# A change to a kernel

A Trainium2 kernel in Tile for eight cores. Each change is traced through the code before it is run; then its result is given, and at the end why.

## The inputs

From the reference program:

~~~python
kernel_name = 'mk_seq_preln_d1_jaxref_r8_c1e600'
_drawn_inputs = setup_float32
def setup_float32(seed: int=0):
    np.random.seed(seed)
    _w = jnp.asarray
    def _L0_attn_setup():
        import jax, jax.numpy as jnp
        import numpy as np
        import math
        N_HEADS = 16
        def _rope_tables(seq_len, head_dim):
            pos = jnp.arange(seq_len, dtype=jnp.float32)
            freqs = jnp.exp(jnp.arange(0, head_dim, 2, dtype=jnp.float32) * (-math.log(10000.0) / head_dim))
            angles = pos[:, None] * freqs[None, :]
            cos_emb = jnp.zeros((seq_len, head_dim), jnp.float32).at[:, 0::2].set(jnp.cos(angles))
            sin_emb = jnp.zeros((seq_len, head_dim), jnp.float32).at[:, 1::2].set(jnp.sin(angles))
            return (cos_emb, sin_emb)
        key = jax.random.key(0)
        ks = jax.random.split(key, 5)
        B, S, D = (2, 256, 128)
        scale = 1.0 / math.sqrt(D)
        return {'x': jax.random.normal(ks[0], (B, S, D), jnp.float32), 'Wq': jax.random.normal(ks[1], (D, D), jnp.float32) * scale, 'Wk': jax.random.normal(ks[2], (D, D), jnp.float32) * scale, 'Wv': jax.random.normal(ks[3], (D, D), jnp.float32) * scale, 'Wo': jax.random.normal(ks[4], (D, D), jnp.float32) * scale}
    _L0_attn_in = _L0_attn_setup()
    def _L0_ffn_setup():
        import jax, jax.numpy as jnp
        import numpy as np
        B, S, H, F, E = (4, 256, 128, 512, 8)
        key = jax.random.key(0)
        ks = jax.random.split(key, 8)
        s = 1.0 / np.sqrt(H)
        sf = 1.0 / np.sqrt(F)
        return {'x': jax.random.normal(ks[0], (B, S, H), jnp.float32), 'wr': jax.random.uniform(ks[1], (H, E), jnp.float32, -s, s), 'br': jax.random.uniform(ks[2], (E,), jnp.float32, -s, s), 'w1': jax.random.uniform(ks[3], (E, H, F), jnp.float32, -s, s), 'b1': jax.random.uniform(ks[4], (E, F), jnp.float32, -s, s), 'w2': jax.random.uniform(ks[5], (E, F, H), jnp.float32, -sf, sf), 'b2': jax.random.uniform(ks[6], (E, H), jnp.float32, -sf, sf)}
    _L0_ffn_in = _L0_ffn_setup()
    _d = {'L0_attn_x': _L0_attn_in['x'], 'L0_attn_Wq': _L0_attn_in['Wq'], 'L0_attn_Wk': _L0_attn_in['Wk'], 'L0_attn_Wv': _L0_attn_in['Wv'], 'L0_attn_Wo': _L0_attn_in['Wo'], 'L0_ffn_wr': _L0_ffn_in['wr'], 'L0_ffn_br': _L0_ffn_in['br'], 'L0_ffn_w1': _L0_ffn_in['w1'], 'L0_ffn_b1': _L0_ffn_in['b1'], 'L0_ffn_w2': _L0_ffn_in['w2'], 'L0_ffn_b2': _L0_ffn_in['b2']}
    _x0 = _d['L0_attn_x']
    _d['L0_attn_x'] = jax.random.normal(jax.random.fold_in(jax.random.key(0), 1), (4, 1024, 128), dtype=_x0.dtype)
    del _x0
    return _d
def setup_float32(seed=0):
    import zlib
    import numpy as np
    out = dict(_drawn_inputs(seed))
    spreads = {}
    factors = {'L0_ffn_b1': 3.119}
    for name, (base, spread) in spreads.items():
        noise = np.random.default_rng([zlib.crc32(name.encode()), seed]).standard_normal(out[name].shape)
        drawn = base * np.exp(spread * noise) if base else spread * noise
        out[name] = jnp.asarray(drawn.astype(out[name].dtype))
    for name, factor in factors.items():
        out[name] = (out[name] * factor).astype(out[name].dtype)
    return out
def setup_inputs():
    return {k: jnp.asarray(v).astype(jnp.bfloat16) for k, v in setup_float32(0).items()}
~~~

## The kernel

This version passes the check below.

~~~python
import math
import ml_dtypes
import numpy as np
import concourse.bass as bass
from concourse import mybir
DT = mybir.dt
A = mybir.AluOpType
AF = mybir.ActivationFunctionType
AX = mybir.AxisListType.X
ENG = mybir.EngineType
BF, F32, F16 = DT.bfloat16, DT.float32, DT.float16
S, D, H, HD, E, F = 1024, 128, 16, 8, 8, 512
EPS = 1e-5
NT = 4
P = "L0_attn_"
G = "L0_ffn_"
def input_shard_spec():
    return {P + "x": (("core_a", "core_b"), None, None)}
def _tables():
    pos = np.arange(S, dtype=np.float64)
    fr = np.exp(np.arange(0, HD, 2, dtype=np.float64) * (-math.log(10000.0) / HD))
    ang = pos[:, None] * fr[None, :]
    t = np.zeros((2, 128, 512), np.float64)
    for half in range(2):
        for q in range(NT):
            tok = half * 512 + np.arange(128) * NT + q
            cols = q * 128 + np.arange(128)
            for j in range(4):
                for i in range(4):
                    t[half, 32 * j + 2 * i, cols] = np.cos(ang[tok, i])
                    t[half, 32 * j + 2 * i + 1, cols] = -np.sin(ang[tok, i])
                t[half, 32 * j + 8, cols] = 1.0
    sel = np.zeros((128, 512), np.float32)
    for h in range(H):
        g, j = divmod(h, 4)
        for r in range(8):
            sel[h * 8 + 2 * (r // 2), g * 128 + 32 * j + r] = 1.0
    ident = np.eye(128, dtype=np.float32)
    cb = np.concatenate([sel, ident], 1).astype(ml_dtypes.bfloat16)
    bcol = np.zeros((128, 1), np.float32)
    for j in range(4):
        bcol[32 * j + 8] = 1.0
    iota = np.tile(np.arange(8, dtype=np.float32)[None], (128, 1))
    cf = np.concatenate([bcol, iota, ident], 1).astype(np.float32)
    return t.astype(np.float16), cb, cf
def kernel(tc, ins, outs):
    nc = tc.nc
    tab_np, cb_np, cf_np = _tables()
    tab_d = nc.inline_tensor(tab_np, name="rope_tab")
    cb_d = nc.inline_tensor(cb_np, name="const_bf")
    cf_d = nc.inline_tensor(cf_np, name="const_f32")
    x_d = ins[P + "x"]
    out = outs[0]
    V = nc.vector
    with (
        tc.sbuf_pool(name="keep", bufs=1) as kp,
        tc.sbuf_pool(name="work", bufs=2) as wp,
        tc.sbuf_pool(name="pexp", bufs=4) as ep,
        tc.psum_pool(name="psc", bufs=2) as psc,
        tc.psum_pool(name="ppv", bufs=1) as ppv,
        tc.psum_pool(name="pms", bufs=1) as pms,
    ):
        msb = pms.tile([128, 2, 256], F32, name="msb")
        turn = [0]
        def ms(shape, dt):
            turn[0] ^= 1
            ap = msb[: shape[0], turn[0], :]
            if dt == BF:
                ap = ap.bitcast(BF)
            n = int(np.prod(shape[1:]))
            ap = ap[:, :n]
            if len(shape) == 3:
                ap = ap.rearrange("p (a b) -> p a b", b=shape[2])
            return ap
        half = nc.sync.partition_id() % 2
        xo = kp.tile([128, 8, 128], BF, name="xo")
        tab = kp.tile([128, 2, 512], F16, name="tab")
        cb = kp.tile([128, 640], BF, name="cb")
        cf = kp.tile([128, 137], F32, name="cf")
        wqk = kp.tile([128, 2, 128], BF, name="wqk")
        wvo = kp.tile([128, 2, 128], BF, name="wvo")
        w1 = kp.tile([128, E, F], BF, name="w1")
        w2 = kp.tile([128, 4, E, 128], BF, name="w2")
        wr = kp.tile([128, E], BF, name="wr")
        br = kp.tile([1, E], BF, name="br")
        b1 = kp.tile([E, F], BF, name="b1")
        b2 = kp.tile([E, 128], BF, name="b2")
        xr = x_d[0].rearrange("(h p q) d -> h p q d", h=2, q=NT)
        hs = [half, 1 - half]
        sel, ident = cb[:, 0:512], cb[:, 512:640]
        bcol, iota8, identf = cf[:, 0:1], cf[:, 1:9], cf[:, 9:137]
        with tc.manual_schedule(engines={ENG.SP}):
            for s in range(2):
                nc.sync.dma_start(out=xo[:, 4 * s : 4 * s + 4, :], in_=xr[bass.ds(hs[s], 1)].squeeze(0))
            for s in range(2):
                nc.sync.dma_start(out=tab[:, s, :], in_=tab_d[bass.ds(hs[s], 1)].squeeze(0))
            nc.sync.dma_start(out=cf[:], in_=cf_d[:, :])
            nc.sync.dma_start(out=wvo[:, 1, :], in_=ins[P + "Wo"][:, :])
            nc.sync.dma_start(out=wr[:], in_=ins[G + "wr"][:, :])
            nc.sync.dma_start(out=br[:], in_=ins[G + "br"][:].unsqueeze(0))
            nc.sync.dma_start(out=b1[:], in_=ins[G + "b1"][:, :])
            nc.sync.dma_start(out=b2[:], in_=ins[G + "b2"][:, :])
            nc.sync.dma_start(out=w1[:], in_=ins[G + "w1"][:, :, :].rearrange("e h f -> h e f"))
            w2r = ins[G + "w2"][:, :, :].rearrange("e (c f) h -> c f e h", c=4)
            for c in range(4):
                nc.sync.dma_start(out=w2[:, c], in_=w2r[c])
        epsc = kp.tile([128, 1], F32, name="epsc")
        nc.gpsimd.memset(epsc[:], EPS)
        scr = kp.tile([128, 1], F32, name="scr")
        vsp = kp.tile([128, 8, H, 9], BF, name="vsp")
        nc.gpsimd.memset(vsp[:], 1.0)
        mhalf = kp.tile([128, 4], F32, name="mhalf")
        nc.gpsimd.memset(mhalf[:], -0.5)
        ones_f = kp.tile([1, 128], F32, name="ones_f")
        nc.gpsimd.memset(ones_f[:], 1.0)
        xnT = kp.tile([128, 8, 128], BF, name="xnT")
        xnTf = xnT[:].rearrange("p q t -> p (q t)")
        ksp = kp.tile([128, 4, 1024], BF, name="ksp")
        qsp = kp.tile([128, 4, 512], BF, name="qsp")
        wts = kp.tile([128, 2, 512], BF, name="wts")
        wvoT = kp.tile([128, 2, 128], BF, name="wvoT")
        wrf = kp.tile([128, E], F32, name="wrf")
        brf = kp.tile([1, E], F32, name="brf")
        def rope(m, g, src, s, c0, n):
            if m == 0:
                V.tensor_tensor(qsp[:, g, c0 : c0 + n], src, tab[:, 0, c0 : c0 + n], A.mult)
            else:
                V.scalar_tensor_tensor(
                    ksp[:, g, s * 512 + c0 : s * 512 + c0 + n], src, bcol, tab[:, s, c0 : c0 + n], A.add, A.mult
                )
        def proj(m, g, dst, s, c0, n):
            nc.tensor.matmul(
                dst,
                lhsT=wts[:, m, g * 128 : g * 128 + 128],
                rhs=xnTf[:, s * 512 + c0 : s * 512 + c0 + n],
                start=True,
                stop=True,
            )
        with tc.manual_schedule(engines={ENG.PE, ENG.Activation}):
            nc.scalar.dma_start(out=wqk[:, 0, :], in_=ins[P + "Wq"][:, :])
            nc.scalar.dma_start(out=cb[:], in_=cb_d[:, :])
            nc.scalar.dma_start(out=wqk[:, 1, :], in_=ins[P + "Wk"][:, :])
            nc.scalar.dma_start(out=wvo[:, 0, :], in_=ins[P + "Wv"][:, :])
            nc.scalar.activation(scr[:], epsc[:], AF.Sqrt)
            pw = psc.tile([128, 3, 512], F32, name="sc")
            for m in range(2):
                nc.tensor.matmul(pw[:, m, :], lhsT=wqk[:, m, :], rhs=sel, start=True, stop=True)
                nc.scalar.activation(wts[:, m, :], pw[:, m, :], AF.Copy)
            nc.tensor.matmul(pw[:, 2, 0:128], lhsT=wvo[:, 0, :], rhs=ident, start=True, stop=True)
            st = kp.tile([128, 8, 6], F32, name="st")
            m2 = kp.tile([128, 8], F32, name="m2")
            d2 = kp.tile([128, 8], F32, name="d2")
            v2 = kp.tile([128, 8], F32, name="v2")
            rs = kp.tile([128, 8], F32, name="rs")
            nb = kp.tile([128, 4], F32, name="nb")
            xn = kp.tile([128, 8, 128], BF, name="xn")
            def stats(s):
                r = slice(4 * s, 4 * s + 4)
                for q in range(4):
                    V.bn_stats(st[:, 4 * s + q, :], xo[:, 4 * s + q, :])
                V.tensor_tensor(d2[:, r], st[:, r, 1], st[:, r, 4], A.subtract)
                V.tensor_tensor(v2[:, r], st[:, r, 2], st[:, r, 5], A.add)
                V.tensor_tensor(d2[:, r], d2[:, r], d2[:, r], A.mult)
                V.scalar_tensor_tensor(v2[:, r], d2[:, r], 32.0, v2[:, r], A.mult, A.add)
                V.tensor_tensor(m2[:, r], st[:, r, 1], st[:, r, 4], A.add)
                V.tensor_scalar(m2[:, r], m2[:, r], 0.5, None, A.mult)
            def norm(q, eng):
                eng.tensor_scalar(xn[:, q, :], xo[:, q, :], m2[:, q : q + 1], rs[:, q : q + 1], A.subtract, A.mult)
            stats(0)
            sd = kp.tile([128, 4], F32, name="sd")
            nc.scalar.activation(sd[:], v2[:, 0:4], AF.Sqrt, scale=1.0 / 128, bias=epsc[:])
            nc.scalar.activation(scr[:], epsc[:], AF.Exp)
            V.reciprocal(rs[:, 0:4], sd[:])
            pt = ms([128, 4, 128], BF)
            for q in range(4):
                norm(q, V)
                nc.tensor.transpose(pt[:, q, :], xn[:, q, :], ident)
            V.tensor_copy(xnT[:, 0:2, :], pt[:, 0:2, :])
            nc.scalar.activation(xnT[:, 2:4, :], pt[:, 2:4, :], AF.Copy)
            pj = psc.tile([128, 3, 512], F32, name="sc")
            proj(0, 0, pj[:, 1, 0:128], 0, 0, 128)
            proj(1, 0, pj[:, 0, :], 0, 0, 512)
            proj(0, 1, pj[:, 1, 128:256], 0, 0, 128)
            proj(1, 1, pj[:, 2, :], 0, 0, 512)
            rope(0, 0, pj[:, 1, 0:128], 0, 0, 128)
            rope(1, 0, pj[:, 0, :], 0, 0, 512)
            rope(0, 1, pj[:, 1, 128:256], 0, 0, 128)
            rope(1, 1, pj[:, 2, :], 0, 0, 512)
            nc.scalar.activation(wvoT[:, 0, :], pw[:, 2, 0:128], AF.Copy)
            def pre_steps():
                stats(1)
                ve = wp.tile([128, 4], F32, name="ve4")
                V.tensor_scalar(ve[:], v2[:, 4:8], 1.0 / 128, EPS, A.mult, A.add)
                nc.gpsimd.tensor_tensor(rs[:, 4:8], ve[:], mhalf[:], A.pow)
                def vproj(s):
                    for hh in range(2):
                        pp = ms([128, 2, 128], F32)
                        for q in range(2):
                            k = 4 * s + 2 * hh + q
                            nc.tensor.matmul(pp[:, q, :], lhsT=xnT[:, k, :], rhs=wvoT[:, 0, :], start=True, stop=True)
                        V.tensor_copy(
                            vsp[:, 4 * s + 2 * hh : 4 * s + 2 * hh + 2, :, 0:8],
                            pp.rearrange("p q (h r) -> p q h r", r=8),
                        )
                vproj(0)
                for q in range(4, 8):
                    norm(q, V)
                yield
                pt = ms([128, 4, 128], BF)
                for q in range(4):
                    nc.tensor.transpose(pt[:, q, :], xn[:, 4 + q, :], ident)
                V.tensor_copy(xnT[:, 4:8, :], pt)
                for g in range(2):
                    for c in range(2):
                        pp = ms([128, 256], F32)
                        proj(1, g, pp, 1, c * 256, 256)
                        rope(1, g, pp, 1, c * 256, 256)
                yield
                vproj(1)
                yield
                for g in (2, 3):
                    pp = ms([128, 128], F32)
                    proj(0, g, pp, 0, 0, 128)
                    rope(0, g, pp, 0, 0, 128)
                    for s in range(2):
                        for c in range(2):
                            pp = ms([128, 256], F32)
                            proj(1, g, pp, s, c * 256, 256)
                            rope(1, g, pp, s, c * 256, 256)
                        yield
                pp = ms([128, 128], F32)
                nc.tensor.matmul(pp, lhsT=wvo[:, 1, :], rhs=ident, start=True, stop=True)
                V.tensor_copy(wvoT[:, 1, :], pp)
                nc.gpsimd.tensor_copy(wrf[:], wr[:])
                nc.gpsimd.tensor_copy(brf[:], br[:])
                for g in range(4):
                    for c0, n in ((128, 128), (256, 256)):
                        pp = ms([128, n], F32)
                        proj(0, g, pp, 0, c0, n)
                        rope(0, g, pp, 0, c0, n)
                    yield
            pvt = {}
            ctxq = [kp.tile([128, 128], BF, name=f"ctxq{b}") for b in range(4)]
            def qk(grp):
                sc = psc.tile([128, 3, 512], F32, name="sc")
                for a in range(4):
                    for u, (b, g, m, j) in enumerate(grp):
                        kt = 4 * m + a
                        nc.tensor.matmul(
                            sc[:, u, a * 128 : a * 128 + 128],
                            lhsT=ksp[32 * j : 32 * j + 9, g, kt * 128 : kt * 128 + 128],
                            rhs=qsp[32 * j : 32 * j + 9, g, b * 128 : b * 128 + 128],
                            start=True,
                            stop=True,
                        )
                n = len(grp)
                pe = ep.tile([128, 3, 512], BF, name="pe")
                nc.scalar.activation(pe[:, :n, :], sc[:, :n, :], AF.Exp, scale=1.0 / math.sqrt(HD))
                return pe
            def normctx(b, h0, h1):
                n = h1 - h0
                rc = wp.tile([128, n, 1], F32, name="rc")
                V.reciprocal(rc[:], pvt[b][:, h0:h1, 8:9])
                V.tensor_tensor(
                    ctxq[b][:, h0 * 8 : h1 * 8].rearrange("p (j r) -> p j r", r=8),
                    pvt[b][:, h0:h1, 0:8],
                    rc[:].to_broadcast([128, n, 8]),
                    A.mult,
                )
            def pv(grp, pe):
                for u, (b, g, m, j) in enumerate(grp):
                    h = 4 * g + j
                    first = b not in pvt
                    if first:
                        pvt[b] = ppv.tile([128, H, 9], F32, name="pv")
                    for a in range(4):
                        nc.tensor.matmul(
                            pvt[b][:, h, :],
                            lhsT=pe[:, u, a * 128 : a * 128 + 128],
                            rhs=vsp[:, 4 * m + a, h, :],
                            start=first and a == 0,
                            stop=m == 1 and a == 3,
                            skip_group_check=True,
                        )
                    if (g, m, j) == (3, 1, 3):
                        normctx(b, 0 if b < 3 else 12, 16)
                    if b == 3 and (g, m, j) == (2, 1, 3):
                        normctx(b, 0, 12)
            x1s = [kp.tile([128, 128], F32, name=f"x1_{b}") for b in range(4)]
            ohs = [kp.tile([128, E], F32, name=f"oh_{b}") for b in range(4)]
            hst = [kp.tile([128, 4, 128], F32, name=f"hst_{b}") for b in range(3)]
            hT = [kp.tile([128, 4, 128], BF, name=f"hT_{b}") for b in range(4)]
            ob = kp.tile([128, 4, 128], BF, name="ob")
            def ffn1(b):
                last = b == 3
                pt = ms([128, 128], BF)
                nc.tensor.transpose(pt, ctxq[b][:], ident)
                cT = wp.tile([128, 128], BF, name="cT")
                V.tensor_copy(cT[:], pt)
                yield 1
                py = ms([128, 128], F32)
                nc.tensor.matmul(py, lhsT=cT[:], rhs=wvoT[:, 1, :], start=True, stop=True)
                x1 = x1s[b]
                V.tensor_tensor(x1[:], py, xo[:, b, :], A.add)
                st2 = wp.tile([128, 6], F32, name="st2")
                mv = wp.tile([128, 2], F32, name="mv")
                V.bn_stats(st2[:], x1[:])
                V.bn_aggr(mv[:], st2[:])
                ve = wp.tile([128, 1], F32, name="ve")
                V.tensor_scalar(ve[:], mv[:, 1:2], EPS, None, A.add)
                r2 = wp.tile([128, 1], F32, name="r2")
                nc.gpsimd.tensor_tensor(r2[:], ve[:], mhalf[:, 0:1], A.pow)
                xn2 = wp.tile([128, 128], F32, name="xn2")
                V.tensor_scalar(xn2[:], x1[:], mv[:, 0:1], r2[:], A.subtract, A.mult)
                yield 2
                yield 2
                px = ms([128, 128], F32)
                nc.tensor.transpose(px, xn2[:], identf)
                xTf = wp.tile([128, 128], F32, name="xTf")
                V.tensor_copy(xTf[:], px)
                xTb = wp.tile([128, 128], BF, name="xTb")
                nc.gpsimd.tensor_copy(xTb[:], xTf[:])
                yield 1
                pr = ms([128, E], F32)
                nc.tensor.matmul(pr, lhsT=xTf[:], rhs=wrf[:], start=True, stop=False)
                nc.tensor.matmul(pr, lhsT=ones_f[:], rhs=brf[:], start=False, stop=True)
                m8 = wp.tile([128, 8], F32, name="m8")
                i8 = wp.tile([128, 8], DT.uint32, name="i8")
                V.max(m8[:], pr)
                V.max_index(i8[:], m8[:], pr)
                oh = wp.tile([128, E], BF, name="oh")
                V.tensor_scalar(oh[:], iota8, i8[:, 0:1], None, A.is_equal)
                nc.gpsimd.tensor_copy(ohs[b][:], oh[:])
                yield 1
                xm = wp.tile([128, E, 128], BF, name="xm")
                for c in range(2):
                    pm = ms([128, 4, 128], BF)
                    for e in range(4):
                        nc.tensor.transpose(
                            pm[:, e, :], oh[:, 4 * c + e : 4 * c + e + 1].to_broadcast([128, 128]), ident
                        )
                    V.tensor_tensor(
                        xm[:, 4 * c : 4 * c + 4, :], pm, xTb[:].unsqueeze(1).to_broadcast([128, 4, 128]), A.mult
                    )
                    yield 1
                po = ms([E, 128], BF)
                nc.tensor.transpose(po, oh[:], ident)
                ohT = wp.tile([E, 128], BF, name="ohT")
                V.tensor_copy(ohT[:], po)
                yield 1
                pb = ms([128, 128], F32)
                nc.tensor.matmul(pb, lhsT=ohT[:], rhs=b2[:], start=True, stop=True)
                V.tensor_tensor(x1[:], pb, x1[:], A.add)
                for c2 in range(2):
                    ph = ms([128, 2, 128], F32)
                    for c in range(2):
                        fc = 2 * c2 + c
                        for e in range(E):
                            nc.tensor.matmul(
                                ph[:, c, :],
                                lhsT=w1[:, e, fc * 128 : fc * 128 + 128],
                                rhs=xm[:, e, :],
                                start=e == 0,
                                stop=False,
                            )
                            if e in (2, 5):
                                yield 0
                        nc.tensor.matmul(
                            ph[:, c, :], lhsT=b1[:, fc * 128 : fc * 128 + 128], rhs=ohT[:], start=False, stop=True
                        )
                        yield 0
                    if last:
                        nc.scalar.activation(hT[b][:, 2 * c2 : 2 * c2 + 2, :], ph, AF.Gelu)
                    else:
                        V.tensor_copy(hst[b][:, 2 * c2 : 2 * c2 + 2, :], ph)
            def ffn2(b):
                pf = psc.tile([128, 3, 512], F32, name="sc")
                acc = x1s[b][:]
                for eh in range(2):
                    for c in range(4):
                        nc.tensor.matmul(
                            pf[:, eh, :],
                            lhsT=hT[b][:, c, :],
                            rhs=w2[:, c, 4 * eh : 4 * eh + 4, :].rearrange("p e h -> p (e h)"),
                            start=c == 0,
                            stop=c == 3,
                        )
                        yield
                    for e4 in range(4):
                        e = 4 * eh + e4
                        nxt = ob[:, b, :] if e == E - 1 else wp.tile([128, 128], F32, name="acc")[:]
                        V.scalar_tensor_tensor(
                            nxt, pf[:, eh, e4 * 128 : e4 * 128 + 128], ohs[b][:, e : e + 1], acc, A.mult, A.add
                        )
                        acc = nxt
            units = []
            for b in range(4):
                order = [(0, 0), (1, 0), (0, 1), (1, 1), (2, 0), (2, 1), (3, 0), (3, 1)] if b == 0 else [
                    (g, m) for g in range(4) for m in range(2)
                ]
                units += [(b, g, m, j) for g, m in order for j in range(4)]
            groups = [units[i : i + 3] for i in range(0, len(units), 3)]
            pend = [pre_steps()]
            def fill():
                while pend:
                    try:
                        next(pend[0])
                        return
                    except StopIteration:
                        pend.pop(0)
            started = set()
            pes = [qk(groups[0])]
            fill()
            pes.append(qk(groups[1]))
            fill()
            for i, grp in enumerate(groups):
                if i >= 1 and i + 1 < len(groups):
                    pes.append(qk(groups[i + 1]))
                pv(grp, pes[i])
                for b in range(3):
                    if b in pvt and b not in started and (b, 3, 1, 3) in grp:
                        started.add(b)
                        pend.append(ffn1(b))
                fill()
            while pend:
                fill()
            for b in range(3):
                nc.scalar.activation(hT[b][:], hst[b][:], AF.Gelu)
            def f2all():
                for b in range(3):
                    yield from ffn2(b)
            f2 = f2all()
            for k in ffn1(3):
                for _ in range(2 * k):
                    next(f2, None)
            for _ in f2:
                pass
            evA = kp.tile([128, 8, 384], BF, name="evA")
            evB = kp.tile([128, 8, 128], BF, name="evB")
            dst = out[:, :, :].flatten().rearrange("(r p q) -> p r q", r=8, p=128)
            def exchange(ev, src, c0, n):
                with tc.collective(replica_groups=[list(range(8))], shared_outs=[ev[:]], sems=1) as cc:
                    (recv,) = cc.sems
                    inc = cc.remote_dma_broadcast_einops(ev[:], src, remote_sem=recv, repeat="R p f -> S p R f")
                    cc.wait_inc(recv, inc if isinstance(inc, int) else 16, acquire=[ev[:]])
                nc.sync.dma_start(out=dst[:, :, c0 : c0 + n], in_=ev[:])
            exchange(evA, ob[:, 0:3, :].rearrange("p t d -> p (t d)"), 0, 384)
            for _ in ffn2(3):
                pass
            exchange(evB, ob[:, 3, :], 384, 128)
~~~

## The check

Each version is built for the chip and then run in the instruction-level simulator with its race detector on. The run must end, and the outputs must be finite and agree with the reference within bounds. A version can fail by a data race, a semaphore race, a deadlock, NaN or inf, wrong values, a read of memory that it has not written, or a refusal by the build. The simulator fills memory that was never written with NaN and refuses most reads of bytes that still belong to an earlier tile. Tile gives a tile its slot at its first write; tiles of one tag take their slots in the order in which the code first writes them, while other ready work may be reordered; a deadlock over slots is found when the kernel is built.

## Change 1, to the kernel above

~~~diff
--- before.py
+++ after.py
@@ -60,18 +60,17 @@
         tc.psum_pool(name="ppv", bufs=1) as ppv,
         tc.psum_pool(name="pms", bufs=1) as pms,
     ):
-        msb = pms.tile([128, 2, 256], F32, name="msb")
-        turn = [0]
-        def ms(shape, dt):
-            turn[0] ^= 1
-            ap = msb[: shape[0], turn[0], :]
+        msb = pms.tile([128, 512], F32, name="msb")
+        def view(ap, shape, dt):
+            ap = ap[: shape[0], :]
             if dt == BF:
                 ap = ap.bitcast(BF)
-            n = int(np.prod(shape[1:]))
-            ap = ap[:, :n]
+            ap = ap[:, : int(np.prod(shape[1:]))]
             if len(shape) == 3:
                 ap = ap.rearrange("p (a b) -> p a b", b=shape[2])
             return ap
+        def ms(shape, dt):
+            return view(msb[:], shape, dt)
         half = nc.sync.partition_id() % 2
         xo = kp.tile([128, 8, 128], BF, name="xo")
         tab = kp.tile([128, 2, 512], F16, name="tab")
@@ -121,21 +120,6 @@
         wvoT = kp.tile([128, 2, 128], BF, name="wvoT")
         wrf = kp.tile([128, E], F32, name="wrf")
         brf = kp.tile([1, E], F32, name="brf")
-        def rope(m, g, src, s, c0, n):
-            if m == 0:
-                V.tensor_tensor(qsp[:, g, c0 : c0 + n], src, tab[:, 0, c0 : c0 + n], A.mult)
-            else:
-                V.scalar_tensor_tensor(
-                    ksp[:, g, s * 512 + c0 : s * 512 + c0 + n], src, bcol, tab[:, s, c0 : c0 + n], A.add, A.mult
-                )
-        def proj(m, g, dst, s, c0, n):
-            nc.tensor.matmul(
-                dst,
-                lhsT=wts[:, m, g * 128 : g * 128 + 128],
-                rhs=xnTf[:, s * 512 + c0 : s * 512 + c0 + n],
-                start=True,
-                stop=True,
-            )
         with tc.manual_schedule(engines={ENG.PE, ENG.Activation}):
             nc.scalar.dma_start(out=wqk[:, 0, :], in_=ins[P + "Wq"][:, :])
             nc.scalar.dma_start(out=cb[:], in_=cb_d[:, :])
@@ -177,68 +161,74 @@
                 nc.tensor.transpose(pt[:, q, :], xn[:, q, :], ident)
             V.tensor_copy(xnT[:, 0:2, :], pt[:, 0:2, :])
             nc.scalar.activation(xnT[:, 2:4, :], pt[:, 2:4, :], AF.Copy)
+            def qblock(b, dst):
+                for g in range(4):
+                    nc.tensor.matmul(
+                        dst[:, g, :],
+                        lhsT=wts[:, 0, g * 128 : g * 128 + 128],
+                        rhs=xnT[:, b, :],
+                        start=True,
+                        stop=True,
+                    )
+                V.tensor_tensor(
+                    qsp[:, :, b * 128 : b * 128 + 128],
+                    dst,
+                    tab[:, 0, b * 128 : b * 128 + 128].unsqueeze(1).to_broadcast([128, 4, 128]),
+                    A.mult,
+                )
+            def kproj(g, s, dst):
+                nc.tensor.matmul(
+                    dst,
+                    lhsT=wts[:, 1, g * 128 : g * 128 + 128],
+                    rhs=xnTf[:, s * 512 : s * 512 + 512],
+                    start=True,
+                    stop=True,
+                )
+                V.scalar_tensor_tensor(
+                    ksp[:, g, s * 512 : s * 512 + 512], dst, bcol, tab[:, s, :], A.add, A.mult
+                )
+            def vproj(s):
+                pp = ms([128, 4, 128], F32)
+                for q in range(4):
+                    nc.tensor.matmul(pp[:, q, :], lhsT=xnT[:, 4 * s + q, :], rhs=wvoT[:, 0, :], start=True, stop=True)
+                V.tensor_copy(
+                    vsp[:, 4 * s : 4 * s + 4, :, 0:8], pp.rearrange("p q (h r) -> p q h r", r=8)
+                )
             pj = psc.tile([128, 3, 512], F32, name="sc")
-            proj(0, 0, pj[:, 1, 0:128], 0, 0, 128)
-            proj(1, 0, pj[:, 0, :], 0, 0, 512)
-            proj(0, 1, pj[:, 1, 128:256], 0, 0, 128)
-            proj(1, 1, pj[:, 2, :], 0, 0, 512)
-            rope(0, 0, pj[:, 1, 0:128], 0, 0, 128)
-            rope(1, 0, pj[:, 0, :], 0, 0, 512)
-            rope(0, 1, pj[:, 1, 128:256], 0, 0, 128)
-            rope(1, 1, pj[:, 2, :], 0, 0, 512)
+            qblock(0, pj[:, 1, :].rearrange("p (g t) -> p g t", g=4))
+            kproj(0, 0, pj[:, 0, :])
+            kproj(1, 0, pj[:, 2, :])
             nc.scalar.activation(wvoT[:, 0, :], pw[:, 2, 0:128], AF.Copy)
-            def pre_steps():
+            def other_ln():
                 stats(1)
                 ve = wp.tile([128, 4], F32, name="ve4")
                 V.tensor_scalar(ve[:], v2[:, 4:8], 1.0 / 128, EPS, A.mult, A.add)
                 nc.gpsimd.tensor_tensor(rs[:, 4:8], ve[:], mhalf[:], A.pow)
-                def vproj(s):
-                    for hh in range(2):
-                        pp = ms([128, 2, 128], F32)
-                        for q in range(2):
-                            k = 4 * s + 2 * hh + q
-                            nc.tensor.matmul(pp[:, q, :], lhsT=xnT[:, k, :], rhs=wvoT[:, 0, :], start=True, stop=True)
-                        V.tensor_copy(
-                            vsp[:, 4 * s + 2 * hh : 4 * s + 2 * hh + 2, :, 0:8],
-                            pp.rearrange("p q (h r) -> p q h r", r=8),
-                        )
                 vproj(0)
                 for q in range(4, 8):
                     norm(q, V)
-                yield
+            def other_t():
                 pt = ms([128, 4, 128], BF)
                 for q in range(4):
                     nc.tensor.transpose(pt[:, q, :], xn[:, 4 + q, :], ident)
                 V.tensor_copy(xnT[:, 4:8, :], pt)
-                for g in range(2):
-                    for c in range(2):
-                        pp = ms([128, 256], F32)
-                        proj(1, g, pp, 1, c * 256, 256)
-                        rope(1, g, pp, 1, c * 256, 256)
-                yield
-                vproj(1)
-                yield
-                for g in (2, 3):
-                    pp = ms([128, 128], F32)
-                    proj(0, g, pp, 0, 0, 128)
-                    rope(0, g, pp, 0, 0, 128)
-                    for s in range(2):
-                        for c in range(2):
-                            pp = ms([128, 256], F32)
-                            proj(1, g, pp, s, c * 256, 256)
-                            rope(1, g, pp, s, c * 256, 256)
-                        yield
+            def wo_t():
                 pp = ms([128, 128], F32)
                 nc.tensor.matmul(pp, lhsT=wvo[:, 1, :], rhs=ident, start=True, stop=True)
                 V.tensor_copy(wvoT[:, 1, :], pp)
                 nc.gpsimd.tensor_copy(wrf[:], wr[:])
                 nc.gpsimd.tensor_copy(brf[:], br[:])
-                for g in range(4):
-                    for c0, n in ((128, 128), (256, 256)):
-                        pp = ms([128, n], F32)
-                        proj(0, g, pp, 0, c0, n)
-                        rope(0, g, pp, 0, c0, n)
-                    yield
+            def qb(b):
+                return lambda: qblock(b, ms([128, 4, 128], F32))
+            def kp_(g, s):
+                return lambda: kproj(g, s, ms([128, 512], F32))
+            chain = [
+                ("M", 0, f)
+                for f in (
+                    other_ln, kp_(2, 0), other_t, kp_(3, 0), kp_(0, 1), kp_(1, 1), lambda: vproj(1),
+                    kp_(2, 1), kp_(3, 1), qb(1), wo_t, qb(2), qb(3),
+                )
+            ]
             pvt = {}
             ctxq = [kp.tile([128, 128], BF, name=f"ctxq{b}") for b in range(4)]
             def qk(grp):
@@ -260,10 +250,10 @@
             def normctx(b, h0, h1):
                 n = h1 - h0
                 rc = wp.tile([128, n, 1], F32, name="rc")
-                V.reciprocal(rc[:], pvt[b][:, h0:h1, 8:9])
+                V.reciprocal(rc[:], pvt[b][0][:, h0:h1, 8:9])
                 V.tensor_tensor(
                     ctxq[b][:, h0 * 8 : h1 * 8].rearrange("p (j r) -> p j r", r=8),
-                    pvt[b][:, h0:h1, 0:8],
+                    pvt[b][0][:, h0:h1, 0:8],
                     rc[:].to_broadcast([128, n, 8]),
                     A.mult,
                 )
@@ -272,10 +262,11 @@
                     h = 4 * g + j
                     first = b not in pvt
                     if first:
-                        pvt[b] = ppv.tile([128, H, 9], F32, name="pv")
+                        full = ppv.tile([128, 512], F32, name="pv")
+                        pvt[b] = full[:, 0:144].rearrange("p (h r) -> p h r", r=9), full
                     for a in range(4):
                         nc.tensor.matmul(
-                            pvt[b][:, h, :],
+                            pvt[b][0][:, h, :],
                             lhsT=pe[:, u, a * 128 : a * 128 + 128],
                             rhs=vsp[:, 4 * m + a, h, :],
                             start=first and a == 0,
@@ -288,18 +279,13 @@
                         normctx(b, 0, 12)
             x1s = [kp.tile([128, 128], F32, name=f"x1_{b}") for b in range(4)]
             ohs = [kp.tile([128, E], F32, name=f"oh_{b}") for b in range(4)]
+            ohTs = [kp.tile([E, 128], BF, name=f"ohT_{b}") for b in range(4)]
             hst = [kp.tile([128, 4, 128], F32, name=f"hst_{b}") for b in range(3)]
             hT = [kp.tile([128, 4, 128], BF, name=f"hT_{b}") for b in range(4)]
             ob = kp.tile([128, 4, 128], BF, name="ob")
-            def ffn1(b):
-                last = b == 3
-                pt = ms([128, 128], BF)
-                nc.tensor.transpose(pt, ctxq[b][:], ident)
-                cT = wp.tile([128, 128], BF, name="cT")
-                V.tensor_copy(cT[:], pt)
-                yield 1
-                py = ms([128, 128], F32)
-                nc.tensor.matmul(py, lhsT=cT[:], rhs=wvoT[:, 1, :], start=True, stop=True)
+            mk_d = [nc.dram_tensor(f"mask_d{b}", [E * 128], BF) for b in range(3)]
+            env = {}
+            def ln_pre(b, py):
                 x1 = x1s[b]
                 V.tensor_tensor(x1[:], py, xo[:, b, :], A.add)
                 st2 = wp.tile([128, 6], F32, name="st2")
@@ -312,18 +298,30 @@
                 nc.gpsimd.tensor_tensor(r2[:], ve[:], mhalf[:, 0:1], A.pow)
                 xn2 = wp.tile([128, 128], F32, name="xn2")
                 V.tensor_scalar(xn2[:], x1[:], mv[:, 0:1], r2[:], A.subtract, A.mult)
-                yield 2
-                yield 2
-                px = ms([128, 128], F32)
-                nc.tensor.transpose(px, xn2[:], identf)
+                env["xn2", b] = xn2
+            def ctx_t(b, pt):
+                nc.tensor.matmul(pt, lhsT=ctxq[b][:], rhs=ident, start=True, stop=True)
+                cT = wp.tile([128, 128], BF, name="cT")
+                V.tensor_copy(cT[:], pt)
+                env["cT", b] = cT
+            def wo(b, py, st):
+                nc.tensor.matmul(
+                    py, lhsT=env["cT", b][:], rhs=wvoT[:, 1, :], start=st, stop=True, skip_group_check=True
+                )
+                ln_pre(b, py)
+            def x_t(b, px, st):
+                nc.tensor.matmul(
+                    px, lhsT=env["xn2", b][:], rhs=identf, start=st, stop=True, skip_group_check=True
+                )
                 xTf = wp.tile([128, 128], F32, name="xTf")
                 V.tensor_copy(xTf[:], px)
                 xTb = wp.tile([128, 128], BF, name="xTb")
                 nc.gpsimd.tensor_copy(xTb[:], xTf[:])
-                yield 1
-                pr = ms([128, E], F32)
-                nc.tensor.matmul(pr, lhsT=xTf[:], rhs=wrf[:], start=True, stop=False)
-                nc.tensor.matmul(pr, lhsT=ones_f[:], rhs=brf[:], start=False, stop=True)
+                env["xT", b] = xTf, xTb
+            def router(b, pr, st):
+                xTf, _ = env["xT", b]
+                nc.tensor.matmul(pr, lhsT=xTf[:], rhs=wrf[:], start=st, stop=False, skip_group_check=True)
+                nc.tensor.matmul(pr, lhsT=ones_f[:], rhs=brf[:], start=False, stop=True, skip_group_check=True)
                 m8 = wp.tile([128, 8], F32, name="m8")
                 i8 = wp.tile([128, 8], DT.uint32, name="i8")
                 V.max(m8[:], pr)
@@ -331,51 +329,107 @@
                 oh = wp.tile([128, E], BF, name="oh")
                 V.tensor_scalar(oh[:], iota8, i8[:, 0:1], None, A.is_equal)
                 nc.gpsimd.tensor_copy(ohs[b][:], oh[:])
-                yield 1
+                env["oh", b] = oh
+            def oh_t(b, po):
+                nc.tensor.matmul(po, lhsT=env["oh", b][:], rhs=ident, start=True, stop=True)
+                V.tensor_copy(ohTs[b][:], po)
+            def mask_dma(b):
+                mk = wp.tile([128, E * 128], BF, name="mk")
+                nc.sync.dma_start(out=mk_d[b][:].rearrange("(e t) -> e t", e=E), in_=ohTs[b][:])
+                nc.sync.dma_start(out=mk[:], in_=mk_d[b][:].unsqueeze(0).to_broadcast([128, E * 128]))
+                env["mk", b] = mk
+            def f1_steps(b, ph):
+                xm = env["xm", b]
+                steps = []
+                def part(fc, lo, hi):
+                    def go():
+                        for e in range(lo, hi):
+                            if e < E:
+                                nc.tensor.matmul(
+                                    ph[:, fc, :],
+                                    lhsT=w1[:, e, fc * 128 : fc * 128 + 128],
+                                    rhs=xm[:, e, :],
+                                    start=e == 0,
+                                    stop=False,
+                                )
+                            else:
+                                nc.tensor.matmul(
+                                    ph[:, fc, :],
+                                    lhsT=b1[:, fc * 128 : fc * 128 + 128],
+                                    rhs=ohTs[b][:],
+                                    start=False,
+                                    stop=True,
+                                )
+                        if hi == 9:
+                            if b < 3:
+                                V.tensor_copy(hst[b][:, fc, :], ph[:, fc, :])
+                            elif fc % 2 == 1:
+                                nc.scalar.activation(hT[b][:, fc - 1 : fc + 1, :], ph[:, fc - 1 : fc + 1, :], AF.Gelu)
+                    return go
+                for fc in range(4):
+                    steps += [(False, part(fc, 0, 5)), (True, part(fc, 5, 9))]
+                return steps
+            f1 = []
+            free = [True]
+            def xm_step(b):
                 xm = wp.tile([128, E, 128], BF, name="xm")
-                for c in range(2):
-                    pm = ms([128, 4, 128], BF)
-                    for e in range(4):
-                        nc.tensor.transpose(
-                            pm[:, e, :], oh[:, 4 * c + e : 4 * c + e + 1].to_broadcast([128, 128]), ident
-                        )
-                    V.tensor_tensor(
-                        xm[:, 4 * c : 4 * c + 4, :], pm, xTb[:].unsqueeze(1).to_broadcast([128, 4, 128]), A.mult
-                    )
-                    yield 1
-                po = ms([E, 128], BF)
-                nc.tensor.transpose(po, oh[:], ident)
-                ohT = wp.tile([E, 128], BF, name="ohT")
-                V.tensor_copy(ohT[:], po)
-                yield 1
-                pb = ms([128, 128], F32)
-                nc.tensor.matmul(pb, lhsT=ohT[:], rhs=b2[:], start=True, stop=True)
-                V.tensor_tensor(x1[:], pb, x1[:], A.add)
-                for c2 in range(2):
-                    ph = ms([128, 2, 128], F32)
-                    for c in range(2):
-                        fc = 2 * c2 + c
-                        for e in range(E):
-                            nc.tensor.matmul(
-                                ph[:, c, :],
-                                lhsT=w1[:, e, fc * 128 : fc * 128 + 128],
-                                rhs=xm[:, e, :],
-                                start=e == 0,
-                                stop=False,
-                            )
-                            if e in (2, 5):
-                                yield 0
-                        nc.tensor.matmul(
-                            ph[:, c, :], lhsT=b1[:, fc * 128 : fc * 128 + 128], rhs=ohT[:], start=False, stop=True
-                        )
-                        yield 0
-                    if last:
-                        nc.scalar.activation(hT[b][:, 2 * c2 : 2 * c2 + 2, :], ph, AF.Gelu)
-                    else:
-                        V.tensor_copy(hst[b][:, 2 * c2 : 2 * c2 + 2, :], ph)
-            def ffn2(b):
-                pf = psc.tile([128, 3, 512], F32, name="sc")
+                V.tensor_tensor(
+                    xm[:],
+                    env["mk", b][:].rearrange("p (e t) -> p e t", e=E),
+                    env["xT", b][1][:].unsqueeze(1).to_broadcast([128, E, 128]),
+                    A.mult,
+                )
+                env["xm", b] = xm
+                f1.extend(f1_steps(b, ms([128, 4, 128], F32)))
+            def ffn_chain(b):
+                nxt = pvt
+                return [
+                    ("M", 0, lambda: ctx_t(b, ms([128, 128], F32))),
+                    ("P", 1, lambda: wo(b, nxt[b + 1][1][:, 144:272], False)),
+                    ("P", 3, lambda: x_t(b, nxt[b + 1][1][:, 272:400], False)),
+                    ("P", 1, lambda: router(b, nxt[b + 1][1][:, 400:408], False)),
+                    ("M", 1, lambda: (oh_t(b, ms([E, 128], F32)), mask_dma(b))),
+                    ("N", 4, lambda: xm_step(b)),
+                ]
+            units = []
+            for b in range(4):
+                order = [(g, m) for m in range(2) for g in range(4)] if b == 0 else [
+                    (g, m) for g in range(4) for m in range(2)
+                ]
+                units += [(b, g, m, j) for g, m in order for j in range(4)]
+            groups = [units[i : i + 3] for i in range(0, len(units), 3)]
+            tick = [0]
+            def fill():
+                tick[0] += 1
+                did = False
+                if chain:
+                    kind, delay, fn = chain[0]
+                    if tick[0] >= env.get("last", 0) + delay and (kind != "M" or free[0]):
+                        chain.pop(0)
+                        fn()
+                        env["last"] = tick[0]
+                        did = kind == "M"
+                if not did and f1:
+                    free[0], fn = f1.pop(0)
+                    fn()
+            pes = [qk(groups[0])]
+            fill()
+            pes.append(qk(groups[1]))
+            fill()
+            for i, grp in enumerate(groups):
+                if i + 2 < len(groups):
+                    pes.append(qk(groups[i + 2]))
+                pv(grp, pes[i])
+                for b in range(3):
+                    if (b, 3, 1, 3) in grp:
+                        chain += ffn_chain(b)
+                fill()
+            for b in range(3):
+                nc.scalar.activation(hT[b][:], hst[b][:], AF.Gelu)
+            pf = [psc.tile([128, 3, 512], F32, name="sc") for _ in range(2)]
+            def ffn2(b, pf):
                 acc = x1s[b][:]
+                pb = pf[:, 2, 0:128]
                 for eh in range(2):
                     for c in range(4):
                         nc.tensor.matmul(
@@ -386,6 +440,9 @@
                             stop=c == 3,
                         )
                         yield
+                    if eh == 0 and b < 3:
+                        nc.tensor.matmul(pb, lhsT=ohTs[b][:], rhs=b2[:], start=True, stop=True)
+                        V.tensor_tensor(x1s[b][:], pb, x1s[b][:], A.add)
                     for e4 in range(4):
                         e = 4 * eh + e4
                         nxt = ob[:, b, :] if e == E - 1 else wp.tile([128, 128], F32, name="acc")[:]
@@ -393,48 +450,44 @@
                             nxt, pf[:, eh, e4 * 128 : e4 * 128 + 128], ohs[b][:, e : e + 1], acc, A.mult, A.add
                         )
                         acc = nxt
-            units = []
-            for b in range(4):
-                order = [(0, 0), (1, 0), (0, 1), (1, 1), (2, 0), (2, 1), (3, 0), (3, 1)] if b == 0 else [
-                    (g, m) for g in range(4) for m in range(2)
-                ]
-                units += [(b, g, m, j) for g, m in order for j in range(4)]
-            groups = [units[i : i + 3] for i in range(0, len(units), 3)]
-            pend = [pre_steps()]
-            def fill():
-                while pend:
-                    try:
-                        next(pend[0])
-                        return
-                    except StopIteration:
-                        pend.pop(0)
-            started = set()
-            pes = [qk(groups[0])]
-            fill()
-            pes.append(qk(groups[1]))
-            fill()
-            for i, grp in enumerate(groups):
-                if i >= 1 and i + 1 < len(groups):
-                    pes.append(qk(groups[i + 1]))
-                pv(grp, pes[i])
-                for b in range(3):
-                    if b in pvt and b not in started and (b, 3, 1, 3) in grp:
-                        started.add(b)
-                        pend.append(ffn1(b))
+            while f1 or chain:
                 fill()
-            while pend:
-                fill()
-            for b in range(3):
-                nc.scalar.activation(hT[b][:], hst[b][:], AF.Gelu)
             def f2all():
                 for b in range(3):
-                    yield from ffn2(b)
+                    yield from ffn2(b, pf[b % 2])
             f2 = f2all()
-            for k in ffn1(3):
-                for _ in range(2 * k):
+            def more(n):
+                for _ in range(n):
                     next(f2, None)
-            for _ in f2:
-                pass
+            acc3 = pvt[3][1]
+            ctx_t(3, ms([128, 128], F32))
+            wo(3, acc3[:, 144:272], False)
+            more(3)
+            x_t(3, acc3[:, 272:400], False)
+            more(1)
+            router(3, acc3[:, 400:408], False)
+            more(2)
+            pm = ms([128, 8, 128], BF)
+            oh3 = env["oh", 3]
+            xm3 = wp.tile([128, E, 128], BF, name="xm")
+            env["xm", 3] = xm3
+            for e in range(E):
+                nc.tensor.transpose(pm[:, e, :], oh3[:, e : e + 1].to_broadcast([128, 128]), ident)
+            for c in range(2):
+                V.tensor_tensor(
+                    xm3[:, 4 * c : 4 * c + 4, :],
+                    pm[:, 4 * c : 4 * c + 4, :],
+                    env["xT", 3][1][:].unsqueeze(1).to_broadcast([128, 4, 128]),
+                    A.mult,
+                )
+            oh_t(3, pf[1][0:E, 2, 256:384])
+            pb = pf[1][:, 2, 384:512]
+            more(2)
+            nc.tensor.matmul(pb, lhsT=ohTs[3][:], rhs=b2[:], start=True, stop=True)
+            V.tensor_tensor(x1s[3][:], pb, x1s[3][:], A.add)
+            for _, fn in f1_steps(3, ms([128, 4, 128], F32)):
+                fn()
+            more(100)
             evA = kp.tile([128, 8, 384], BF, name="evA")
             evB = kp.tile([128, 8, 128], BF, name="evB")
             dst = out[:, :, :].flatten().rearrange("(r p q) -> p r q", r=8, p=128)
@@ -445,6 +498,6 @@
                     cc.wait_inc(recv, inc if isinstance(inc, int) else 16, acquire=[ev[:]])
                 nc.sync.dma_start(out=dst[:, :, c0 : c0 + n], in_=ev[:])
             exchange(evA, ob[:, 0:3, :].rearrange("p t d -> p (t d)"), 0, 384)
-            for _ in ffn2(3):
+            for _ in ffn2(3, pf[1]):
                 pass
             exchange(evB, ob[:, 3, :], 384, 128)
~~~

### Trace

1. The hunks, in order.
   - `msb` becomes one [128, 512] F32 bank without the two-way `turn`.
   - `rope`/`proj` become `qblock`, `kproj` and `vproj`, up to 512 columns each.
   - `pre_steps` becomes a 13-entry `chain`.
   - `pvt[b]` becomes a pair: a 144-column view and the full 512-column bank.
   - `ffn1` is split into `ctx_t`, `wo`, `x_t`, `router`, `oh_t`, `mask_dma`, `xm_step` and the `f1` list; masks go through DRAM `mk_d` into tag `mk`.
   - `wo`, `x_t` and `router` write columns 144:408 of a `pv` bank with start=False.
   - Block 0 orders m outside g; `qk` runs two groups ahead; `fill` counts ticks.
   - The three Gelu activations now stand before the drain `while f1 or chain`.
   - `pf` is a pair of `sc` tiles, and block 3's tail is written out by hand.

2. Shapes in `msb`. A [128, 512] F32 row is 2048 bytes, one bank. `pm = ms([128, 8, 128], BF)` takes 1024 bf16, also 2048 bytes. The broadcast in `qblock` reads `tab` as [128, 4, 128] against a 512-column PSUM input. One PSUM tensor input per VectorE instruction is kept. These fit.

3. Does each early producer come before its reader? `fill` runs twice before the loop, so loop index i has tick i+3, and one chain entry runs per tick.
   - `kp_(2, 0)` is entry 2, tick 2; `qk(groups[2])`, units 6 to 8, first needs g=2 at i=0, after tick 2.
   - `kp_(3, 0)` is tick 4 (i=1); group 4, units 12 to 14, is issued at i=2.
   - `kp_(0, 1)` is tick 5 (i=2); group 5 holds unit 16 and is issued at i=3.
   - `kp_(1, 1)` is tick 6 (i=3); group 6 holds unit 20 and is issued at i=4.
   - `vproj(1)` is tick 7 (i=4); `pv` of group 5 is at i=5.
   - `kp_(2, 1)` and `kp_(3, 1)` are ticks 8 and 9 (i=5, 6); groups 8 and 9 come at i=6, 7.
   - `qb(1)` is tick 10 (i=7); group 10 holds unit 32 and is issued at i=8.
   
   Every producer is in place one trip ahead.

4. Can the single bank be overwritten while an F1 accumulation is open? `free[0]` is False after `part(fc, 0, 5)` and True after `part(fc, 5, 9)`, and an "M" entry needs it True. For b<3 the finished column block is copied to `hst` inside the second part. An "M" entry between two fc values therefore finds nothing open, and its start=True clears bits nobody still needs. This closes.

5. Does `pvt[b + 1]` exist when `wo` runs? Unit 31 lies in group 10 beside unit 32, unit 63 in group 21 beside 64 and 65, and unit 95 ends group 31. `wo` comes at least one tick after `ctx_t`, so `pv` of the next group has created the tile even for b=2. Its first matmul's start=True cleared the bank's bits, so `wo(b)` overwrites. Block 0's and block 1's uses of `pvt[1]` and `pvt[2]` end at ticks 19 and 31, before the next `pv` tiles begin at i=21 (tick 24) and i=32 (tick 35).

6. The chains by tick. Block 0: `ctx_t` 14, `wo` 15, `x_t` 18, `router` 19, `oh_t` 20, `xm_step` 24, with its first F1 part also at 24. Block 1 is appended at tick 24. At 25 `free` is False, so `ctx_t` runs at 26, `wo` 27, `x_t` 30, `router` 31, `oh_t` 33, `xm_step` 37. Block 0's eight parts end at tick 32.

7. Block 2 is appended at i=31, tick 34, behind `xm_step(1)`. Its `ctx_t` runs at 39 (38 is blocked by `free`), `wo` 40, `x_t` 43, `router` 44. The 128 units make 43 groups, so the last trip is i=42, tick 45. At 45 the part before it was fc=3's first, so `oh_t(2)` is blocked and F1 of block 1 finishes instead. When the loop ends, `oh_t(2)`, `mask_dma(2)`, `xm_step(2)` and all eight F1 parts of block 2 remain. Even with no blocking, delays of 0+1+3+1+1+4 after tick 34 put `xm_step(2)` at tick 44, and eight parts cannot fit by 45.

8. What stands right after the loop? `for b in range(3): nc.scalar.activation(hT[b][:], hst[b][:], AF.Gelu)`, then `pf`, then `ffn2`, and only then `while f1 or chain: fill()`. The only writer of `hst[2]` is `V.tensor_copy(hst[b][:, fc, :], ph[:, fc, :])` inside `part`, reached for b=2 solely in that later drain. Is there an earlier writer under that name? `hst` is created by `kp.tile` with no memset, so none. Dependencies follow code order, which makes the copy come after the Gelu rather than before it. The Activation queue is also under `manual_schedule`, so the Gelu keeps its place. It therefore reads a tile with no write before it. `hst[0]` is complete at tick 32 and `hst[1]` at tick 45, so b=0 and b=1 are sound.

9. Block 3's scratch columns. `wo(3, acc3[:, 144:272], False)` targets `pvt[3][1]`, which block 2 already used for `wo`, `x_t` and `router` at the same columns. Is there a start=True in that bank in between? `pv` starts only at the first unit of b=3, unit 96 in group 32 (tick 35), before block 2's `wo` at tick 40. The Trainium skill's PSUM page says a matmul without the first-matmul flag adds where the written bit is set, so block 3's projection would add onto block 2's. `x_t(3)` and `router(3)` meet the same stale bits. This gives finite wrong values, a second fault.

10. Remaining places. `mk_d` is written and then read on the SP queue with a dependency through the DRAM tensor. The Trainium skill's DMA page says such a read needs the first DMA's completion wait, which Tile's tracking supplies. `oh_t(3)` and block 3's bias use columns 256:512 of the third bank of `pf[1]`, apart from block 1's `pb` at 0:128. Nothing there comes ahead of step 8.

11. Weighing. Step 8 holds on every schedule, because the tick count fixes it while the code is being traced: the Gelu for block 2 reads `hst[2]` before anything has written it. Step 9 is also certain but shows only in the final values, behind step 8. If the unwritten bytes were merely let through, they would appear as NaN, but the read itself is the first event. The forecast is failure by a read of unwritten memory.

Verdict before the run: it reads memory that it has not written, or goes out of bounds (chance of passing: 3 in 100).

### Result

The version read memory that it had not written, or went out of bounds.

~~~text
concourse.bass_interp.WorkerFailure: Worker process crashed during simulation: 1 (exit code 1), 2 (exit code 1), 3 (exit code 1), 4 (exit code 1), 5 (exit code 1), 6 (exit code 1), 7 (exit code 1), 8 (exit code 1)
Worker 1 raised RuntimeError: Attempt to read data for sbuf tensor hst_2_234 (id: 55) accessed memory that's uninitialized
(The other workers' errors are in this exception's `raised`, and on stderr.)
~~~

## Trying a fix

Step 8 found it: `hst_2_234` is `hst[2]`, read by the Gelu loop placed before `while f1 or chain:`; 1 to 8 are the workers. The drain must precede the loop. Step 9's stale bits are mended too: block 3's three scratch groups get start=True.

~~~diff
--- before.py
+++ after.py
@@ -425,4 +425,6 @@
                         chain += ffn_chain(b)
                 fill()
+            while f1 or chain:
+                fill()
             for b in range(3):
                 nc.scalar.activation(hT[b][:], hst[b][:], AF.Gelu)
@@ -451,6 +453,4 @@
                         )
                         acc = nxt
-            while f1 or chain:
-                fill()
             def f2all():
                 for b in range(3):
@@ -462,9 +462,9 @@
             acc3 = pvt[3][1]
             ctx_t(3, ms([128, 128], F32))
-            wo(3, acc3[:, 144:272], False)
+            wo(3, acc3[:, 144:272], True)
             more(3)
-            x_t(3, acc3[:, 272:400], False)
+            x_t(3, acc3[:, 272:400], True)
             more(1)
-            router(3, acc3[:, 400:408], False)
+            router(3, acc3[:, 400:408], True)
             more(2)
             pm = ms([128, 8, 128], BF)
~~~

The drain now records all four copies into `hst[2]` before the Gelu. It uses only `msb`, so no `sc` slot is needed early. Each start=True clears bits, not data, in a bank whose attention sums feed `ctxq[3]` beforehand, and each scratch result is consumed before the next group. The untested tail is the main risk: the shared third bank of `pf[1]` and the full-bank `pm`. Both appear ordered, so a pass is expected. Chance of passing: 86 in 100.

The patched version passed the check.

The pass confirms the moved drain and block 3's start=True flags together; neither was run alone, and the patched version was not run on a chip. The patch cures both faults. `wo(3)`'s flag alone would clear the bits; those of `x_t(3)` and `router(3)` are harmless extras. No overlap is given up: for blocks 0 to 2 the drain issues nothing on the Activation queue, so the first two Gelus wait for nothing more.

## Why change 1 failed

The check refuses most reads of unwritten memory, this Gelu's among them, and Tile's dependencies follow code order. Before the change the same Gelu loop stood after `while pend: fill()`, by whose end every copy into `hst` had been issued.

The second fault came with the change too: the earlier kernel opened the same groups in `msb` with start=True.

A chip would be harmed by the first fault too (not run): `hT[2]` is never recomputed, so `ffn2(2)` would use activations of whatever bytes lay in `hst[2]`.

The trace in hindsight. Step 8 decided the verdict, on the ticks of steps 6 and 7, which recount correctly. Step 1 is loose on one point: `vproj` does not come from `rope`/`proj`, but stood already inside `pre_steps` and was moved and widened. The failing run stopped at the Gelu, so step 9's second fault was never seen in a result; it rests on the code and the rule for the written bits. The patched version does not have it. Step 10's tracking through `mk_d` rested on an unprinted mechanism; the patched version's run raised no complaint, in the simulator only.

To carry over. When a consumer is placed before the loop that drains queued work, count the ticks to see whether the last block's producers have been issued by then. When a bank is reused with start=False, look for a start=True between the two uses.
